# A change to a kernel

A Trainium2 kernel in raw Bass. Each change is traced through the code before it is run; then its result is given, and at the end why.

## The inputs

From the reference program:

~~~python
kernel_name = 'mk_conv_preact_d4_conv_nchw2048_r2_3e54d6'
~~~

The reference program's inputs, by name, type and shape:

~~~text
x: float32 [4, 1024, 32, 32]
L0_conv_cfc_w: float32 [1024, 3]
L0_conv_bn_w: float32 [1024]
L0_conv_bn_b: float32 [1024]
L1_conv_cfc_w: float32 [1024, 3]
L1_conv_bn_w: float32 [1024]
L1_conv_bn_b: float32 [1024]
L2_conv_cfc_w: float32 [1024, 3]
L2_conv_bn_w: float32 [1024]
L2_conv_bn_b: float32 [1024]
L3_conv_conv_w: float32 [1024, 1024, 1, 9]
L3_conv_conv_b: float32 [1024]
L3_conv_prelu_a: float32 []
~~~

## The kernel

This version passes the check below. Parts that the changes do not touch are left out, as marked.

~~~python
import concourse.bass as bass
from concourse import mybir
from contextlib import ExitStack
import itertools
def gated_norm_and_column_scan_kernel(nc, x_cols, w_t, gate_params, conv_bias, prelu_slope, out_cols):
    fp32 = mybir.dt.float32
    fp32r = mybir.dt.float32r
    bf16 = mybir.dt.bfloat16
    fp16 = mybir.dt.float16
    i32 = mybir.dt.int32
    ALU = mybir.AluOpType
    ACT = mybir.ActivationFunctionType
    AX = mybir.AxisListType
    P, CT, COLS, NH = x_cols.shape
    N = 4
    H = NH // N
    C = CT * P
    PIX = H * COLS
    LAYERS = gate_params.shape[1]
    GROUP = C // 32
    NSTAT = 3
    MEDIAN_RANK = C * NSTAT // 2 - 1
    GN_EPS = 1e-5
    FIRST_PULL, FIRST_SPAN = 0.703952253, 2.38924456
    THIRD = 0.375
    BN_DIV = 1.0 / (1.0 + 1e-5) ** 0.5
    HALF = C // 2
    STEPS = 2 * (COLS - 1)
    SEARCH_LO, SEARCH_WIDTH = -149 / 256, 2.0
    MARKS = 8
    SHARES = P // (N * MARKS)
    ROUNDS = 8
    STEP = [SEARCH_WIDTH / MARKS ** (k + 1) for k in range(ROUNDS)]
    MARKED = N * MARKS
    TERMS = MARKED + 2
    VALUES = NSTAT * CT
    EACH = VALUES // SHARES // 2 * P
    COUNT_LIMIT = 2 * MEDIAN_RANK + 0.5 - SHARES * EACH
    BIG = 1e30
    COPY_COL = COLS - 4
    WARM_UPS = 16
    ctx = ExitStack()
    with ctx:
        def sb(name, shape, dt=fp32):
            return ctx.enter_context(nc.sbuf_tensor(name, shape, dt))
        def pb(name, shape, dt=fp32):
            return ctx.enter_context(nc.psum_tensor(name, shape, dt))
        def sem(name):
            return ctx.enter_context(nc.semaphore(name))
        x_sb = sb("x_sb", [P, CT, COLS, NH])
        pairing = ExitStack()
        pairs = pairing.enter_context(nc.sbuf_tensor("pairs", [P, 4 * C + P], fp32))
# ... lines 53 to 55 left out
        w_raw = landing.enter_context(nc.sbuf_tensor("w_raw", [P, CT, C], fp32))
# ... lines 57 to 59 left out
        ident = sb("ident", [P, P])
        a_scale = sb("a_scale", [P, N, CT])
        a_shift = sb("a_shift", [P, N, CT])
        g_scale = sb("g_scale", [P, N, CT])
        g_shift = sb("g_shift", [P, N, CT])
# ... lines 65 to 69 left out
        def tmp(name, shape, dt=fp32):
            return scratch.enter_context(nc.sbuf_tensor(name, shape, dt))
# ... lines 72 to 76 left out
        cent = tmp("cent", [P, 1 + NSTAT, N, CT])
        grown = tmp("grown", [P, 2, N, CT])
        unit = tmp("unit", [P, N, NSTAT, CT])
        tall = tmp("tall", [P, N, NSTAT, CT])
        cube = tmp("cube", [P, N, NSTAT + 1, CT])
        below_flags = tmp("below_flags", [P, EACH], mybir.dt.uint8)
        params = tmp("params", [P, LAYERS, NSTAT + 2, CT])
        group_ones = tmp("group_ones", [P, P])
        ones_bf = tmp("ones_bf", [P, P], bf16)
        ones = tmp("ones", [P, P])
        eights = tmp("eights", [P, P // MARKS])
        places = tmp("places", [P, P // MARKS])
        own = tmp("own", [P, 2 * N])
        cells = tmp("cells", [P, 2 * MARKED])
        cell_once = tmp("cell_once", [P, TERMS], fp16)
        cell_twice = tmp("cell_twice", [P, TERMS], fp16)
        last_once = tmp("last_once", [P, 2, N, MARKS + 1], fp16)
        last_twice = tmp("last_twice", [P, 2, N, MARKS + 1], fp16)
        next_rank = tmp("next_rank", [P, 2, N, MARKS + 1], bf16)
        last_moves = tmp("last_moves", [P, 2, N, MARKS + 1])
        floors = tmp("floors", [P, 2, N])
        lo_by_image = tmp("lo_by_image", [P, N])
        below = tmp("below", [P, ROUNDS], fp16)
        balance = tmp("balance", [P, ROUNDS], fp16)
        spread = tmp("spread", [P, 2, N, VALUES])
        tops = tmp("tops", [P, 2 * N])
        middle = tmp("middle", [2 * N, 1])
        fold = tmp("fold", [2 * N, N])
        rstd = tmp("rstd", [P, 2, N, CT])
        var = tmp("var", [P, 2, N, CT])
        t1 = tmp("t1", [P, 2, N, CT])
        t2 = tmp("t2", [P, 2, N, CT])
        gate = tmp("gate", [P, N, CT])
        grow = tmp("grow", [P, N, CT])
        pull = tmp("pull", [P, N, CT])
        scaled = tmp("scaled", [P, N, CT])
        pulled = tmp("pulled", [P, N, CT])
        scratch.close()
        s_hi = sb("s_hi", [P, CT, NH], fp32r)
# ... lines 116 to 120 left out
        ps_values = spreading.enter_context(nc.psum_tensor("ps_values", [P, 2 * 512], fp32))
        spreading.close()
        ps_prods = pb("ps_prods", [P, 2 * HALF])
        ps_prod = [ps_prods[:, c * HALF:(c + 1) * HALF] for c in range(2)]
        ps_turns = pb("ps_turns", [P, 2 * 512])
        ps_turn = [ps_turns[:, r * 512:(r + 1) * 512] for r in range(2)]
        ps_below = pb("ps_below", [P, 2 * 512])
        ps_group = pb("ps_group", [P, 512])
        ps_pair = ps_group[:, 0:2 * N * CT]
        ps_means = ps_group[:, N * CT:2 * N * CT]
        ps_cells = [ps_group[:, 128 + 64 * r:128 + 64 * r + TERMS] for r in range(2)]
        ps_last = ps_group[:, 256:256 + 2 * N * (MARKS + 1)]
        ps_second = pb("ps_second", [P, 512])
        ps_var = ps_second[:, 0:N * CT]
        ps_mid = ps_second[:, 64:64 + P]
        ps_med = ps_second[:, 256:256 + N]
        ps_lows = ps_second[:, 384:384 + N]
        ps_warm = ps_below[:, 0:512]
        x_loaded = [[sem(f"x_loaded{ct}_{b}") for b in range(2)] for ct in range(CT)]
        act_summed = sem("act_summed")
# ... lines 141 to 152 left out
        dve_link = sem("dve_link")
        means_asked = sem("means_asked")
        means_given = sem("means_given")
        vars_asked = sem("vars_asked")
        vars_given = sem("vars_given")
        consts_ready = sem("consts_ready")
        unit_ready = sem("unit_ready")
        dve_copied = sem("dve_copied")
        act_copied = sem("act_copied")
        pool_copied = sem("pool_copied")
        x_back = sem("x_back")
        spread_low = sem("spread_low")
        spread_high = sem("spread_high")
        thr_ready = sem("thr_ready")
        lows_given = sem("lows_given")
        lo_ready = sem("lo_ready")
        act_counted = sem("act_counted")
        dve_counted = sem("dve_counted")
        cells_counted = sem("cells_counted")
        floors_ready = sem("floors_ready")
        tops_ready = sem("tops_ready")
        tops_turned = sem("tops_turned")
# ... lines 175 to 201 left out
        W_THIRDS = 3 * CT
        MASKS = 4
        CONSTS = 11 + 2 * (ROUNDS - 1)
        def w_third(tile, q):
            return tile[:, q // 3, q % 3 * C // 3:(q % 3 + 1) * C // 3]
        def over_rows(v, cts=CT):
            return v[:, :, :].rearrange("p n c -> p c n").unsqueeze(3).broadcast_to([P, cts, N, H])
        def column(w, ct0=0, cts=CT):
            return x_sb[:, ct0:ct0 + cts, bass.ds(w, 1), :].rearrange("p c w m -> p c (w m)")
        def by_image(col):
            return col.rearrange("p c (n h) -> p c n h", n=N)
        waste = [t[:, :].rearrange("p (w h) -> p w h", w=COLS) for t in (ps_prods, ps_turns)]
        def vector_images(ct):
            return N if ct == CT - 1 else 0
        SUMMED = range(1, CT - 1)
# ... lines 217 to 220 left out
        def copies(k):
            pair = x_sb[:, k, COPY_COL:COPY_COL + 2, :].rearrange("p w m -> p (w m)")
            each = unit[:, :, k, :].rearrange("p n c -> p c n").unsqueeze(3).broadcast_to([P, CT, N, MARKS])
            return pair.rearrange("p (c n j) -> p c n j", n=N, j=MARKS), each
        def copied(t):
            return x_sb[:, t // 2, COPY_COL + t % 2, :]
        moves = stage[:, HALF:HALF + ROUNDS * TERMS].rearrange("p (k t) -> p k t", k=ROUNDS)
# ... lines 228 to 233 left out
        def _(sp):
            for ct in range(CT):
                for b in range(2):
                    cols = slice(b * COLS // 2, (b + 1) * COLS // 2)
                    sp.dma_start(x_sb[:, ct, cols, :], x_cols[:, ct, cols, :]).then_inc(x_loaded[ct][b], 16)
            for ct in range(CT):
                sp.dma_start(w_raw[:, ct, :], w_t[:, ct, :]).then_inc(w_loaded[ct], 16)
            sp.wait_ge(spread_high, LAYERS)
            sp.dma_start(x_sb[:, :, COPY_COL:COLS, :], x_cols[:, :, COPY_COL:COLS, :]).then_inc(x_back, 16)
            sp.wait_ge(state_ready, 4)
            sp.dma_start(stage_col, x_cols[:, :, COLS - 1, :]).then_inc(x_again, 16)
            with sp.Fori(0, COLS - 2) as b:
                w = COLS - 1 - b
                sp.compute_val(w)
                sp.wait_ge(out_ready, b + 1)
                sp.dma_start(stage_col, x_cols[:, :, bass.ds(w - 1, 1), :].rearrange("p c w m -> p c (w m)"))\
                    .then_inc(x_again, 16)
                sp.dma_start(out_cols[bass.ds(w, 1)].rearrange("w p (c m) -> p c (w m)", c=CT), column(w))\
                    .then_inc(out_stored, 16)
            sp.wait_ge(out_ready, COLS - 1)
            sp.dma_start(out_cols[1].rearrange("p (c m) -> p c m", c=CT), column(1)).then_inc(out_stored, 16)
            for q in range(4):
                pair = slice(2 * q, 2 * q + 2)
                sp.wait_ge(column_added, (STEPS - 1) * 4 + q + 5)
                sp.dma_start(out_cols[0].rearrange("p (c m) -> p c m", c=CT)[:, pair, :], column(0, 2 * q, 2))\
                    .then_inc(out_stored, 16)
            sp.wait_ge(out_stored, (COLS + 3) * 16)
        @block.gpsimd
        def _(pool):
            pool.memset(ident[:, :], 0.0).then_inc(masks_started, 1)
            pool.memset(group_ones[:, :], 1.0 / GROUP).then_inc(masks_started, 1)
            pool.memset(ones_bf[:, :], 1.0).then_inc(masks_ready, 1)
            pool.memset(ones[:, :], 1.0).then_inc(masks_ready, 1)
            pool.wait_ge(masks_started, 2)
            pool.affine_select(out=ident[:, :], in_=ident[:, :], compare_op=ALU.not_equal, fill=1.0,
                               base=0, pattern=[[-1, P]], channel_multiplier=1).then_inc(masks_ready, 1)
            quads = P // GROUP
            by_group = group_ones[:, :].rearrange("p (q c) -> p q c", q=quads)
# ... lines 272 to 281 left out
            pool.affine_select(out=eights[:, :], in_=eights[:, :], compare_op=ALU.is_ge, fill=0.0,
                               base=0, pattern=[[-MARKS, P // MARKS]], channel_multiplier=1).then_inc(masks_started, 1)
            pool.iota(places[:, :], [[-MARKS, P // MARKS]], base=1, channel_multiplier=1,
                      allow_small_or_imprecise_dtypes=True).then_inc(masks_started, 1)
            pool.wait_ge(masks_started, 6)
            pool.affine_select(out=eights[:, :], in_=eights[:, :], compare_op=ALU.is_ge, fill=0.0,
# ... lines 288 to 303 left out
            for t in (cell_once, cell_twice):
                pool.memset(t[:, MARKED:TERMS], 0.0).then_inc(consts_ready, 1)
            for t in (last_once, last_twice, next_rank):
                pool.memset(t[:, :, :, :], 0.0).then_inc(masks_started, 1)
            pool.memset(last_moves[:, :, :, :], STEP[-1]).then_inc(consts_ready, 1)
            pool.wait_ge(masks_started, started + 5)
            by_mark = cells[:, 0:MARKED].rearrange("p (n j) -> p n j", n=N)
            for t, weight in ((cell_once, 1.0), (cell_twice, 2.0)):
                pool.tensor_scalar(t[:, 0:MARKED], cells[:, 0:MARKED], weight, 0.0, ALU.mult, ALU.add)\
                    .then_inc(consts_ready, 1)
            for t, weight in ((last_once, 1.0), (last_twice, 2.0)):
                for u in range(2):
                    pool.tensor_scalar(t[:, u, :, 0:MARKS], by_mark, weight, 0.0, ALU.mult, ALU.add)\
                        .then_inc(consts_ready, 1)
            pool.memset(next_rank[:, 1, :, 0:MARKS], -2.0 / P).then_inc(consts_ready, 1)
            pool.tensor_scalar(moves[:, 0, MARKED:MARKED + 1], places[:, 0:1], STEP[0], SEARCH_LO, ALU.mult, ALU.add)\
                .then_inc(consts_ready, 1)
            for k in range(ROUNDS - 1):
                pool.tensor_scalar(moves[:, k, 0:MARKED].rearrange("p (n j) -> p n j", n=N),
                                   own[:, 0:N].unsqueeze(2).broadcast_to([P, N, MARKS]), STEP[k], 0.0,
                                   ALU.mult, ALU.add).then_inc(consts_ready, 1)
                pool.tensor_scalar(moves[:, k, MARKED + 1:TERMS], places[:, 0:1], STEP[k + 1] - STEP[k], 0.0,
                                   ALU.mult, ALU.add).then_inc(consts_ready, 1)
            firsts = ident[:, 0:MARKED].rearrange("p (n j) -> p n j", n=N)[:, :, 0]
            pool.tensor_scalar(ident_mean, ident[:, :], 1.0 / PIX, 0.0, ALU.mult, ALU.add).then_inc(scale_ready, 1)
            for ct in SUMMED:
                for b in range(2):
                    pool.wait_ge(x_loaded[ct][b], 16)
                    if ct - SUMMED[0] >= 2:
                        pool.wait_ge(pairs_read, 2 * (ct - SUMMED[0] - 2) + b + 1)
# ... lines 334 to 338 left out
            pool.tensor_scalar(neg_slope[:, :], slope[:, :], -1.0, 0.0, ALU.mult, ALU.add).then_inc(folded, 1)
            for layer in range(LAYERS):
                pool.tensor_scalar(params[:, layer, NSTAT, :], params[:, layer, NSTAT, :], BN_DIV, 0.0,
                                   ALU.mult, ALU.add).then_inc(folded, 1)
                pool.wait_ge(folded, 2 * layer + 3)
                pool.tensor_tensor(params[:, layer, 0:NSTAT, :], params[:, layer, 0:NSTAT, :],
                                   params[:, layer, NSTAT, :].unsqueeze(1).broadcast_to([P, NSTAT, CT]),
                                   ALU.mult).then_inc(folded, 1)
            pool.wait_ge(consts_ready, CONSTS)
            w_thirds = iter(range(W_THIRDS))
            def split_low():
                for q in itertools.islice(w_thirds, 1):
                    pool.wait_ge(w_hi_done, q // 3 + 1)
                    pool.tensor_tensor(w_third(w_lo, q), w_third(w_raw, q), w_third(w_hi, q).bitcast(fp32), ALU.subtract)\
                        .then_inc(w_lo_done, 1)
            for layer in range(LAYERS):
                pool.wait_ge(unit_ready, 2 * layer + 2)
                pool.tensor_copy(*copies(2)).then_inc(pool_copied, 1)
                pool.wait_ge(spread_high, layer + 1)
                split_low()
                for k in range(1, ROUNDS):
                    pool.wait_ge(thr_ready, layer * (ROUNDS - 1) + k)
                    if k == ROUNDS - 1:
                        pool.tensor_scalar(lo_by_image[:, :], firsts, moves[:, k, MARKED:MARKED + 1], 0.0,
                                           ALU.mult, ALU.add).then_inc(lo_ready, 1)
                    split_low()
        @block.scalar
        def _(act):
            act.dma_start(params[:, :, :, :], gate_params).then_inc(params_loaded, 16)
            act.dma_start(bias[:, :], conv_bias).then_inc(params_loaded, 16)
            act.dma_start(slope[:, :], prelu_slope.partition_broadcast(P)).then_inc(params_loaded, 16)
            act.wait_ge(masks_ready, 2)
            act.activation(ps_prods[0:2 * N, 0:1], ones[0:2 * N, 0:1], ACT.Sigmoid).then_inc(act_summed, 1)
            passes = 1
            def plane_sum(plane, func, out, **affine):
                nonlocal passes
                if passes >= 2:
                    act.wait_ge(act_summed, passes - 1)
                act.activation(waste[passes % 2][:, 0:plane.shape[1], :], plane, func,
                               accum_out=out, **affine).then_inc(act_summed, 1)
                passes += 1
            def plane_of(n, ct):
                return x_sb[:, ct, :, n * H:(n + 1) * H]
            for ct in range(CT - 1):
                for b in range(2):
# ... lines 384 to 398 left out
            def split_high(count):
                for ct in itertools.islice(w_tiles, count):
                    act.wait_ge(w_loaded[ct], 16)
                    act.activation(w_hi[:, ct, :], w_raw[:, ct, :], ACT.Copy).then_inc(w_hi_done, 1)
            def count_signs(layer, k):
                with nc.allow_low_precision(reason="whole numbers up to 384 are exact in float16"):
                    act.activation(act_signs, ps_halves[0], ACT.Sign, bias=moves[:, k, MARKED:MARKED + 1], scale=-1.0,
                                   accum_out=balance[:, k:k + 1]).then_inc(act_counted, 1)
            split_high(3)
            act.wait_ge(consts_ready, CONSTS)
            for layer in range(LAYERS):
                act.wait_ge(unit_ready, 2 * layer + 1)
                act.activation(*copies(1), ACT.Copy).then_inc(act_copied, 1)
                act.wait_ge(spread_low, layer + 1)
                if layer > 0:
                    act.wait_ge(act_counted, layer * ROUNDS)
                count_signs(layer, 0)
                for k in range(1, ROUNDS):
                    act.wait_ge(thr_ready, layer * (ROUNDS - 1) + k)
                    act.wait_ge(act_counted, layer * ROUNDS + k)
                    count_signs(layer, k)
                act.wait_ge(logits_ready, layer + 1)
# ... lines 421 to 424 left out
            def copy_raw(i, c, r, bank=None):
                half = slice(r * 256, r * 256 + 256)
                act.wait_ge(column_added, i * 4 + (2 * c + r + 3))
                act.activation(act_buf[:, half], ps_prod[c if bank is None else bank][:, half], ACT.Copy)                    .then_inc(raw_copied, 1)
            def biased_sides(i, c, r):
                act.wait_ge(transposed, i * 4 + (2 * c + r + 1))
# ... lines 431 to 460 left out
        def _(pe):
            pe.wait_ge(masks_ready, MASKS)
            pe.wait_ge(consts_ready, CONSTS)
            def keep_warm(count, bank):
                for _ in range(count):
                    pe.matmul(bank[:, :], ones_bf[:, :], ones_bf[:, :].unsqueeze(1).broadcast_to([P, 4, P]), start=True, stop=True)
# ... lines 467 to 479 left out
            keep_warm(11, ps_warm)
            flat = "p n c -> p (n c)"
            for layer in range(LAYERS + 1):
                pe.wait_ge(means_asked, layer + 1)
                if layer == 0:
                    pe.matmul(ps_means, group_ones[:, :], cent[:, 1, :, :].rearrange(flat), start=True, stop=True)\
                        .then_inc(means_given, 1)
                    keep_warm(2, ps_warm)
                    pe.wait_ge(vars_asked, 1)
                    pe.matmul(ps_var, group_ones[:, :], cent[:, 0, :, :].rearrange(flat), start=True, stop=True)\
                        .then_inc(vars_given, 1)
                else:
                    pe.matmul(ps_pair, group_ones[:, :], grown[:, :, :, :].rearrange("p a n c -> p (a n c)"),
                              start=True, stop=True).then_inc(means_given, 1)
                if layer == LAYERS:
                    break
                if layer > 0:
                    keep_warm(6, ps_warm)
                keep_warm(8, ps_warm)
                for t in range(2 * NSTAT):
# ... lines 500 to 503 left out
                    elif t == 4:
                        pe.wait_ge(pool_copied, layer + 1)
                    last = pe.transpose(ps_halves[t // NSTAT][:, t % NSTAT * P:(t % NSTAT + 1) * P], copied(t), ident[:, :])
                    if t == NSTAT - 1:
                        last.then_inc(spread_low, 1)
                last.then_inc(spread_high, 1)
                def over_lanes(counts, k):
                    return counts[:, k:k + 1].broadcast_to([P, P])
                for k in range(ROUNDS - 1):
                    keep_warm(2, ps_warm)
                    pe.wait_ge(act_counted, layer * ROUNDS + k + 1)
                    pe.matmul(ps_cells[k % 2], over_lanes(balance, k), cell_once[:, :], start=True, stop=False)
                    pe.wait_ge(dve_counted, layer * ROUNDS + k + 1)
                    pe.matmul(ps_cells[k % 2], over_lanes(below, k), cell_twice[:, :], start=False, stop=True)\
                        .then_inc(cells_counted, 1)
                k = ROUNDS - 1
                pe.wait_ge(lo_ready, layer + 1)
                pe.matmul(ps_lows, ones[:, :], lo_by_image[:, :], start=True, stop=True).then_inc(lows_given, 1)
                both = "p u n j -> p (u n j)"
                pe.matmul(ps_last, ones_bf[:, :], next_rank[:, :, :, :].rearrange(both), start=True, stop=False)
                pe.wait_ge(act_counted, layer * ROUNDS + k + 1)
                pe.matmul(ps_last, over_lanes(balance, k), last_once[:, :, :, :].rearrange(both), start=False, stop=False)
                pe.wait_ge(dve_counted, layer * ROUNDS + k + 1)
                pe.matmul(ps_last, over_lanes(below, k), last_twice[:, :, :, :].rearrange(both), start=False, stop=True)\
                    .then_inc(floors_ready, 1)
                keep_warm(2, ps_warm)
                pe.wait_ge(tops_ready, layer + 1)
                pe.matmul(ps_mid[0:2 * N, 0:P], tops[:, :], ident[:, :], start=True, stop=True)\
                    .then_inc(tops_turned, 1)
                keep_warm(1, ps_warm)
                pe.wait_ge(median_ready, layer + 1)
                pe.matmul(ps_med, middle[:, 0:1].broadcast_to([2 * N, P]), fold[:, :], start=True, stop=True)\
                    .then_inc(median_spread, 1)
                keep_warm(5, ps_warm)
            pe.wait_ge(w_lo_done, W_THIRDS)
            for _ in range(WARM_UPS):
                pe.matmul(ps_warm, w_hi[:, 0, 0:P], w_hi[:, 0, 0:HALF], start=True, stop=True)
            def unit_products(c, k, between=None, part=None, low=None):
                cols = slice(0, HALF) if part is None else slice(part * 256, part * 256 + 256)
                out = ps_prod[0 if part else c][:, cols]
                w_cols = slice(c * HALF + cols.start, c * HALF + cols.stop)
                pe.matmul(out, s_hi[:, k, :], w_hi[:, k, w_cols], start=(k == 0), stop=False)
                if between:
                    between()
                pe.matmul(out, s_hi[:, k, :], w_lo[:, k, w_cols], start=False, stop=False)
                if low:
                    low()
                return pe.matmul(out, s_lo[:, k, :], w_hi[:, k, w_cols],
                                 start=False, stop=(k == CT - 1))
            def turn(r, copies):
                pe.wait_ge(raw_copied, copies)
                for j in range(2):
                    q = 2 * r + j
                    last = pe.transpose(ps_turn[r][:, j * P:(j + 1) * P], act_buf[:, q * P:(q + 1) * P], ident[:, :])
                last.then_inc(transposed, 1)
# ... lines 559 to 641 left out
        def _(dve):
            links = [0]
            def mark(ins):
                links[0] += 1
                ins.then_inc(dve_link, 1)
                return links[0]
            def after(count):
                dve.wait_ge(dve_link, count)
            def link(ins):
                after(mark(ins))
            def rsqrt_seed(out, a):
                return dve.tensor_scalar(out.bitcast(i32), a.bitcast(i32), -0.5, float(0x5F1FFFF9), ALU.mult, ALU.add)
            def rsqrt_steps(out, a, u, v):
                link(dve.scalar_tensor_tensor(v, u, -THIRD * FIRST_PULL, a, ALU.mult, ALU.mult))
                link(dve.scalar_tensor_tensor(out, v, THIRD * FIRST_PULL * FIRST_SPAN, out, ALU.add, ALU.mult))
                link(dve.tensor_tensor(u, out, out, ALU.mult))
                link(dve.scalar_tensor_tensor(v, u, -1.0 / THIRD ** 2, a, ALU.mult, ALU.mult))
                link(dve.scalar_tensor_tensor(u, v, 10.0 / 3.0, v, ALU.add, ALU.mult))
                link(dve.scalar_tensor_tensor(out, u, 5.0, out, ALU.add, ALU.mult))
            group_var, plane_var = var[:, 0, :, :], var[:, 1, :, :]
            group_rstd, plane_rstd = rstd[:, 0, :, :], rstd[:, 1, :, :]
            def plane_tops(ct, cols, out):
                return dve.tensor_reduce(out, x_sb[:, ct, cols, :].rearrange("p w (n h) -> p n w h", n=N), AX.XY, ALU.max)
            def plane_means(ct):
                first = vector_images(ct)
                dve.wait_ge(pairs_read, 2 * (ct - SUMMED[0]) + 2)
                dve.tensor_reduce(mean_var[:, first:N, ct, 0],
                                  ps_sums[ct % 2].rearrange("p (w n h) -> p n w h", w=4, n=N)[:, first:N, :, :],
                                  AX.XY, ALU.add).then_inc(means_summed, 1)
            for ct in range(CT):
# ... lines 672 to 688 left out
            dve.wait_ge(act_summed, act_passes)
            dve.tensor_copy(cent[:, 1, :, :], mean_var[:, :, :, 0]).then_inc(means_asked, 1)
            halves = mark(dve.tensor_tensor(cent[:, 2, :, :], half_max[:, 0, :, :], half_max[:, 1, :, :], ALU.max))
            dve.tensor_scalar(plane_var, mean_var[:, :, :, 1], PIX / (PIX - 1.0), 1e-30, ALU.mult, ALU.max)
# ... lines 693 to 696 left out
            def layer_constants():
                dve.memset(a_scale[:, :, :], 1.0)
                dve.memset(a_shift[:, :, :], 0.0)
                dve.wait_ge(masks_ready, MASKS)
                dve.wait_ge(consts_ready, CONSTS)
                dve.wait_ge(params_loaded, 48)
                dve.wait_ge(folded, 2 * LAYERS + 2)
                added = mark(dve.tensor_tensor(fold[:, :], ident[0:2 * N, 0:N], ident[0:2 * N, N:2 * N], ALU.add))
                dve.tensor_copy(cube[:, :, NSTAT, :],
                                params[:, 0, NSTAT + 1, :].unsqueeze(1).broadcast_to([P, N, CT]))
                after(added)
                dve.tensor_scalar(fold[:, :], fold[:, :], -0.5, None, ALU.mult)
            def first_norm():
                dve.wait_ge(means_given, 1)
                means = ps_means.rearrange("p (n c) -> p n c", n=N)
                link(dve.tensor_tensor(cent[:, 1:3, :, :], cent[:, 1:3, :, :],
                                       means.unsqueeze(1).broadcast_to([P, 2, N, CT]), ALU.subtract))
                link(dve.tensor_tensor(t2[:, 0, :, :], cent[:, 1, :, :], cent[:, 1, :, :], ALU.mult))
                dve.scalar_tensor_tensor(cent[:, 0, :, :], plane_var, (PIX - 1.0) / PIX, t2[:, 0, :, :],
                                         ALU.mult, ALU.add).then_inc(vars_asked, 1)
                dve.tensor_scalar(pull[:, :, :], means, -1.0, None, ALU.mult)
                layer_constants()
                dve.wait_ge(vars_given, 1)
                link(dve.tensor_scalar(group_var.rearrange("p n c -> p (n c)"), ps_var, GN_EPS, None, ALU.add))
                both = "p a n c -> p (a n c)"
                out, a, u, v = (t[:, :, :, :].rearrange(both) for t in (rstd, var, t1, t2))
                link(rsqrt_seed(out, a))
                link(dve.tensor_tensor(u, out, out, ALU.mult))
                rsqrt_steps(out, a, u, v)
                link(dve.tensor_tensor(cent[:, 3, :, :], plane_var, plane_rstd, ALU.mult))
            def next_norm(layer):
                by_two = grow[:, :, :].unsqueeze(1).broadcast_to([P, 2, N, CT])
                link(dve.tensor_tensor(grow[:, :, :], gate[:, :, :], group_rstd, ALU.mult))
                link(dve.scalar_tensor_tensor(grown[:, :, :, :], by_two, 1.0, cent[:, 0:2, :, :], ALU.add, ALU.mult))
                dve.scalar_tensor_tensor(grown[:, 0, :, :], grow[:, :, :], 1.0, grown[:, 0, :, :], ALU.add, ALU.mult)\
                    .then_inc(means_asked, 1)
                dve.tensor_tensor(pulled[:, :, :], pull[:, :, :], grow[:, :, :], ALU.mult)
                link(dve.tensor_tensor(scaled[:, :, :], a_scale[:, :, :], grow[:, :, :], ALU.mult))
                dve.tensor_tensor(pull[:, :, :], pull[:, :, :], pulled[:, :, :], ALU.add)
                link(dve.scalar_tensor_tensor(cent[:, 2:4, :, :], by_two, 1.0, cent[:, 2:4, :, :], ALU.add, ALU.mult))
                dve.wait_ge(means_given, layer + 1)
                squares, means = (ps_pair.rearrange("p (a n c) -> p a n c", a=2, n=N)[:, a, :, :] for a in range(2))
                one, two = t1[:, 0, :, :], t2[:, 0, :, :]
                done = mark(dve.tensor_scalar(two, means, 1.0, None, ALU.mult))
                dve.tensor_tensor(pull[:, :, :], pull[:, :, :], means, ALU.subtract)
                after(done)
                done = mark(dve.scalar_tensor_tensor(one, two, -1.0, two, ALU.mult, ALU.mult))
                if layer < LAYERS:
                    dve.tensor_tensor(cent[:, 1, :, :], grown[:, 1, :, :], means, ALU.subtract)
                after(done)
                done = mark(dve.scalar_tensor_tensor(group_var, one, GN_EPS, squares, ALU.add, ALU.add))
                if layer < LAYERS:
                    dve.tensor_tensor(cent[:, 2, :, :], cent[:, 2, :, :], means, ALU.subtract)
                after(done)
                done = mark(rsqrt_seed(group_rstd, group_var))
                dve.tensor_tensor(a_scale[:, :, :], a_scale[:, :, :], scaled[:, :, :], ALU.add)
                after(done)
                done = mark(dve.tensor_tensor(one, group_rstd, group_rstd, ALU.mult))
                dve.tensor_tensor(a_shift[:, :, :], a_shift[:, :, :], pulled[:, :, :], ALU.add)
                after(done)
                rsqrt_steps(group_rstd, group_var, one, two)
            def median(layer):
                values = unit[:, :, :, :].rearrange("p n k c -> p n (k c)")
                dve.wait_ge(spread_high, layer + 1)
                for k in range(ROUNDS):
                    if k > 0:
                        dve.wait_ge(thr_ready, layer * (ROUNDS - 1) + k)
                    with nc.allow_low_precision(reason="whole numbers up to 384 are exact in float16"):
                        dve.tensor_scalar(below_flags[:, :], ps_halves[1], moves[:, k, MARKED:MARKED + 1], 0.0,
                                          ALU.is_lt, ALU.add, accum_out=below[:, k:k + 1]).then_inc(dve_counted, 1)
                    if k < ROUNDS - 1:
                        if layer > 0 and k == 0:
                            dve.tensor_tensor(t1[:, 0, :, :], cent[:, 1, :, :], cent[:, 1, :, :], ALU.mult)
                        if layer > 0 and k == 1:
                            dve.scalar_tensor_tensor(t2[:, 0, :, :], cent[:, 3, :, :], (PIX - 1.0) / PIX,
                                                     cent[:, 3, :, :], ALU.mult, ALU.mult)
                        if layer > 0 and k == 2:
                            dve.tensor_tensor(cent[:, 0, :, :], t1[:, 0, :, :], t2[:, 0, :, :], ALU.add)
                        dve.wait_ge(cells_counted, layer * (ROUNDS - 1) + k + 1)
                        dve.scalar_tensor_tensor(moved, ps_cells[k % 2], COUNT_LIMIT, moves[:, k, :],
                                                 ALU.is_le, ALU.mult,
                                                 accum_out=moves[:, k + 1, MARKED:MARKED + 1]).then_inc(thr_ready, 1)
                dve.wait_ge(lows_given, layer + 1)
                link(dve.tensor_scalar(last_moves[:, :, :, MARKS], ps_lows.unsqueeze(1).broadcast_to([P, 2, N]),
                                       -STEP[-1], None, ALU.add))
                dve.wait_ge(floors_ready, layer + 1)
                link(dve.scalar_tensor_tensor(last_moved, ps_last.rearrange("p (u n j) -> p u n j", u=2, n=N),
                                              COUNT_LIMIT, last_moves[:, :, :, :], ALU.is_le, ALU.mult))
                link(dve.tensor_reduce(floors[:, :, :], last_moved, AX.X, ALU.add))
                each = values.unsqueeze(1).broadcast_to([P, 2, N, VALUES])
                link(dve.tensor_tensor(spread[:, :, :, :], each,
                                       floors[:, :, :].unsqueeze(3).broadcast_to([P, 2, N, VALUES]), ALU.is_lt))
                link(dve.scalar_tensor_tensor(spread[:, :, :, :], spread[:, :, :, :], -BIG, each,
                                              ALU.mult, ALU.subtract))
                dve.tensor_reduce(tops[:, :].rearrange("p (u n) -> p u n", u=2),
                                  spread[:, :, :, :], AX.X, ALU.max)\
                    .then_inc(tops_ready, 1)
                dve.wait_ge(tops_turned, layer + 1)
                dve.tensor_reduce(middle[:, :], ps_mid[0:2 * N, 0:P], AX.X, ALU.max).then_inc(median_ready, 1)
                dve.wait_ge(median_spread, layer + 1)
            for layer in range(LAYERS):
                if layer == 0:
                    first_norm()
                else:
                    dve.tensor_copy(cube[:, :, NSTAT, :],
                                    params[:, layer, NSTAT + 1, :].unsqueeze(1).broadcast_to([P, N, CT]))
                    next_norm(layer)
                dve.tensor_tensor(unit[:, :, 0:2, :].rearrange("p n k c -> p k n c"), cent[:, 1:3, :, :],
                                  group_rstd.unsqueeze(1).broadcast_to([P, 2, N, CT]), ALU.mult).then_inc(unit_ready, 1)
                dve.tensor_tensor(unit[:, :, 2, :], cent[:, 3, :, :], group_rstd, ALU.mult).then_inc(unit_ready, 1)
                dve.wait_ge(unit_ready, 2 * layer + 1)
                dve.tensor_copy(*copies(0)).then_inc(dve_copied, 1)
                median(layer)
                flat = "p n k c -> p n (k c)"
                link(dve.tensor_tensor(tall[:, :, :, :].rearrange(flat), unit[:, :, :, :].rearrange(flat),
                                       ps_med.unsqueeze(2).broadcast_to([P, N, VALUES]), ALU.subtract))
                dve.tensor_tensor(cube[:, :, 0:NSTAT, :], tall[:, :, :, :], tall[:, :, :, :], ALU.mult)
                weights = params[:, layer, 0:NSTAT, :].unsqueeze(1).broadcast_to([P, N, NSTAT, CT])
                link(dve.tensor_tensor(tall[:, :, :, :], tall[:, :, :, :], weights, ALU.mult))
                link(dve.tensor_tensor(cube[:, :, 0:NSTAT, :], cube[:, :, 0:NSTAT, :], tall[:, :, :, :], ALU.mult))
                dve.tensor_reduce(gate[:, :, :], cube[:, :, :, :].rearrange("p n k c -> p n c k"), AX.X, ALU.add)\
                    .then_inc(logits_ready, 1)
                dve.wait_ge(gates_ready, layer + 1)
            next_norm(LAYERS)
            dve.tensor_tensor(g_scale[:, :, :], a_scale[:, :, :], group_rstd, ALU.mult)
            link(dve.tensor_tensor(g_shift[:, :, :], pull[:, :, :], group_rstd, ALU.mult))
            def norm_column(w, count):
                dve.tensor_tensor(by_image(column(w)), by_image(column(w)), over_rows(g_scale), ALU.mult)\
                    .then_inc(norm_scaled, 1)
                dve.wait_ge(norm_scaled, count + 1)
                dve.tensor_tensor(by_image(column(w)), by_image(column(w)), over_rows(g_shift), ALU.add)\
                    .then_inc(norm_ready, 1)
            def state_high(pair, ct0, nth):
                dve.wait_ge(column_added, nth)
                dve.tensor_scalar(s_hi[:, ct0:ct0 + 2, :], pair, 1.0, None, ALU.mult)\
                    .then_inc(hi_written, 1)
            def state_low(pair, ct0, nth):
                dve.wait_ge(hi_written, nth - 4)
                dve.tensor_tensor(s_lo[:, ct0:ct0 + 2, :], pair,
                                  s_hi[:, ct0:ct0 + 2, :].bitcast(fp32), ALU.subtract).then_inc(state_ready, 1)
            def scan_step(i, w, last=False):
                for c in range(2):
                    def add_above(r):
                        y = act_buf[:, r * 256:(r + 1) * 256].rearrange("p (c m) -> p c m", c=2)
                        col = column(w, 4 * c + 2 * r, 2)
                        dve.wait_ge(biased, i * 4 + (2 * c + r + 1))
                        dve.scalar_tensor_tensor(col, y, 0.0, col, ALU.max, ALU.add).then_inc(above_added, 1)
                    def add_below(r):
                        below = ps_below[:, r * 512:r * 512 + 256].rearrange("p (c m) -> p c m", c=2)
                        col = column(w, 4 * c + 2 * r, 2)
                        dve.wait_ge(above_added, i * 4 + (2 * c + r + 1))
                        dve.wait_ge(negated, i * 4 + (2 * c + r + 1))
                        dve.scalar_tensor_tensor(col, below, neg_slope[:, 0:1], col, ALU.mult, ALU.add)\
                            .then_inc(column_added, 1)
# ... lines 851 to 863 left out
            def gated_column(nth):
                dve.wait_ge(x_again, nth * 16)
                dve.tensor_tensor(by_image(stage_col), by_image(stage_col), over_rows(a_scale), ALU.mult)\
                    .then_inc(out_scaled, 1)
                dve.wait_ge(out_scaled, nth)
                dve.tensor_tensor(by_image(stage_col), by_image(stage_col), over_rows(a_shift), ALU.add)\
                    .then_inc(out_shifted, 1)
            def output_column(w, nth, pairs):
                dve.wait_ge(state_ready, pairs)
                dve.wait_ge(out_shifted, nth)
                dve.tensor_tensor(column(w), column(w), stage_col, ALU.add).then_inc(out_ready, 1)
# ... lines 875 to 922 left out
def kernel(x, L0_conv_cfc_w, L0_conv_bn_w, L0_conv_bn_b, L1_conv_cfc_w, L1_conv_bn_w, L1_conv_bn_b,
# ... lines 924 to 942 left out
    args = [nc.dram_tensor(name, a.shape, mybir.dt.from_np(a.dtype), kind="ExternalInput").ap()
            for name, a in arrays.items()]
    out = nc.dram_tensor("out_cols", (w, p, ct * n * h), mybir.dt.float32, kind="ExternalOutput").ap()
# ... lines 946 to 949 left out
~~~

## The check

Each version is built for the chip and then run in the instruction-level simulator with its race detector on. The run must end, and the outputs must be finite and agree with the reference within bounds. A version can fail by a data race, a semaphore race, a deadlock, NaN or inf, wrong values, a read of memory that it has not written, or a refusal by the build. The simulator fills memory that was never written with NaN and refuses most reads of bytes that still belong to an earlier tile. The race detector takes semaphore waits and drains, with what follows from them, as order. Queue order serves between TensorE's matmuls and transposes, except in the row-tile case below; on another engine it does not order a compute instruction's write after an earlier compute instruction's read, whatever the distance. It also counts as data races, when nothing orders them, two engines on one PSUM bank and 32-partition quadrant, reads included; two matmuls from different row tiles of one tiling mode into one bank and quadrant; and two Pool instructions in which different Q7 cores both read or both write the same 16 partitions, the cores being counted from each operand's start partition. A wait on an engine's compute instruction covers its earlier compute instructions. Most reads of SBUF or PSUM bytes last written under another tensor's name are refused, padding included.

## Change 1, to the kernel above

~~~diff
--- before.py
+++ after.py
@@ -22,7 +22,10 @@
     MEDIAN_RANK = C * NSTAT // 2 - 1
     GN_EPS = 1e-5
     FIRST_PULL, FIRST_SPAN = 0.703952253, 2.38924456
-    THIRD = 0.375
+    ROOT_SCALE = -(0.375 * FIRST_PULL ** 5) ** (1.0 / 7.0)
+    ROOT_SPAN = -ROOT_SCALE * FIRST_SPAN
+    ROOT_UNIT = ROOT_SCALE ** 3 / FIRST_PULL ** 2
+    ROOT_LINEAR, ROOT_CONST = -10.0 / 3.0 * ROOT_UNIT, 5.0 * ROOT_UNIT ** 2
     BN_DIV = 1.0 / (1.0 + 1e-5) ** 0.5
     HALF = C // 2
     STEPS = 2 * (COLS - 1)
@@ -95,7 +98,6 @@
         next_rank = tmp("next_rank", [P, 2, N, MARKS + 1], bf16)
         last_moves = tmp("last_moves", [P, 2, N, MARKS + 1])
         floors = tmp("floors", [P, 2, N])
-        lo_by_image = tmp("lo_by_image", [P, N])
         below = tmp("below", [P, ROUNDS], fp16)
         balance = tmp("balance", [P, ROUNDS], fp16)
         spread = tmp("spread", [P, 2, N, VALUES])
@@ -126,7 +128,6 @@
         ps_turn = [ps_turns[:, r * 512:(r + 1) * 512] for r in range(2)]
         ps_below = pb("ps_below", [P, 2 * 512])
         ps_group = pb("ps_group", [P, 512])
-        ps_pair = ps_group[:, 0:2 * N * CT]
         ps_means = ps_group[:, N * CT:2 * N * CT]
         ps_cells = [ps_group[:, 128 + 64 * r:128 + 64 * r + TERMS] for r in range(2)]
         ps_last = ps_group[:, 256:256 + 2 * N * (MARKS + 1)]
@@ -165,7 +166,6 @@
         spread_high = sem("spread_high")
         thr_ready = sem("thr_ready")
         lows_given = sem("lows_given")
-        lo_ready = sem("lo_ready")
         act_counted = sem("act_counted")
         dve_counted = sem("dve_counted")
         cells_counted = sem("cells_counted")
@@ -324,7 +324,6 @@
                                    ALU.mult, ALU.add).then_inc(consts_ready, 1)
                 pool.tensor_scalar(moves[:, k, MARKED + 1:TERMS], places[:, 0:1], STEP[k + 1] - STEP[k], 0.0,
                                    ALU.mult, ALU.add).then_inc(consts_ready, 1)
-            firsts = ident[:, 0:MARKED].rearrange("p (n j) -> p n j", n=N)[:, :, 0]
             pool.tensor_scalar(ident_mean, ident[:, :], 1.0 / PIX, 0.0, ALU.mult, ALU.add).then_inc(scale_ready, 1)
             for ct in SUMMED:
                 for b in range(2):
@@ -358,9 +357,6 @@
                 split_low()
                 for k in range(1, ROUNDS):
                     pool.wait_ge(thr_ready, layer * (ROUNDS - 1) + k)
-                    if k == ROUNDS - 1:
-                        pool.tensor_scalar(lo_by_image[:, :], firsts, moves[:, k, MARKED:MARKED + 1], 0.0,
-                                           ALU.mult, ALU.add).then_inc(lo_ready, 1)
                     split_low()
         @block.scalar
         def _(act):
@@ -489,8 +485,11 @@
                     pe.matmul(ps_var, group_ones[:, :], cent[:, 0, :, :].rearrange(flat), start=True, stop=True)\
                         .then_inc(vars_given, 1)
                 else:
-                    pe.matmul(ps_pair, group_ones[:, :], grown[:, :, :, :].rearrange("p a n c -> p (a n c)"),
-                              start=True, stop=True).then_inc(means_given, 1)
+                    pe.matmul(ps_means, group_ones[:, :], grown[:, 1, :, :].rearrange(flat), start=True, stop=True)\
+                        .then_inc(means_given, 1)
+                    pe.wait_ge(vars_asked, layer + 1)
+                    pe.matmul(ps_var, group_ones[:, :], grown[:, 0, :, :].rearrange(flat), start=True, stop=True)\
+                        .then_inc(vars_given, 1)
                 if layer == LAYERS:
                     break
                 if layer > 0:
@@ -517,10 +516,12 @@
                     pe.matmul(ps_cells[k % 2], over_lanes(below, k), cell_twice[:, :], start=False, stop=True)\
                         .then_inc(cells_counted, 1)
                 k = ROUNDS - 1
-                pe.wait_ge(lo_ready, layer + 1)
-                pe.matmul(ps_lows, ones[:, :], lo_by_image[:, :], start=True, stop=True).then_inc(lows_given, 1)
                 both = "p u n j -> p (u n j)"
                 pe.matmul(ps_last, ones_bf[:, :], next_rank[:, :, :, :].rearrange(both), start=True, stop=False)
+                firsts = ident[:, 0:MARKED].rearrange("p (n j) -> p n j", n=N)[:, :, 0]
+                pe.wait_ge(thr_ready, layer * (ROUNDS - 1) + k)
+                pe.matmul(ps_lows, moves[:, k, MARKED:MARKED + 1].broadcast_to([P, P]), firsts, start=True, stop=True)\
+                    .then_inc(lows_given, 1)
                 pe.wait_ge(act_counted, layer * ROUNDS + k + 1)
                 pe.matmul(ps_last, over_lanes(balance, k), last_once[:, :, :, :].rearrange(both), start=False, stop=False)
                 pe.wait_ge(dve_counted, layer * ROUNDS + k + 1)
@@ -651,13 +652,18 @@
                 after(mark(ins))
             def rsqrt_seed(out, a):
                 return dve.tensor_scalar(out.bitcast(i32), a.bitcast(i32), -0.5, float(0x5F1FFFF9), ALU.mult, ALU.add)
-            def rsqrt_steps(out, a, u, v):
-                link(dve.scalar_tensor_tensor(v, u, -THIRD * FIRST_PULL, a, ALU.mult, ALU.mult))
-                link(dve.scalar_tensor_tensor(out, v, THIRD * FIRST_PULL * FIRST_SPAN, out, ALU.add, ALU.mult))
-                link(dve.tensor_tensor(u, out, out, ALU.mult))
-                link(dve.scalar_tensor_tensor(v, u, -1.0 / THIRD ** 2, a, ALU.mult, ALU.mult))
-                link(dve.scalar_tensor_tensor(u, v, 10.0 / 3.0, v, ALU.add, ALU.mult))
-                link(dve.scalar_tensor_tensor(out, u, 5.0, out, ALU.add, ALU.mult))
+            unit_marks = [0]
+            def root_first(a, u, v):
+                link(dve.scalar_tensor_tensor(v, u, ROOT_SCALE, a, ALU.mult, ALU.mult))
+                return mark(dve.scalar_tensor_tensor(u, v, ROOT_SPAN, v, ALU.add, ALU.mult))
+            def root_base(out, v):
+                return mark(dve.scalar_tensor_tensor(out, v, ROOT_SPAN, out, ALU.add, ALU.mult))
+            def root_second(u, v):
+                return mark(dve.scalar_tensor_tensor(u, v, ROOT_SPAN, u, ALU.add, ALU.mult))
+            def root_sum(u, v):
+                return mark(dve.scalar_tensor_tensor(v, u, ROOT_LINEAR, u, ALU.add, ALU.mult))
+            def rooted(out, v, base):
+                return dve.scalar_tensor_tensor(out, v, ROOT_CONST, base, ALU.add, ALU.mult)
             group_var, plane_var = var[:, 0, :, :], var[:, 1, :, :]
             group_rstd, plane_rstd = rstd[:, 0, :, :], rstd[:, 1, :, :]
             def plane_tops(ct, cols, out):
@@ -722,20 +728,37 @@
                 out, a, u, v = (t[:, :, :, :].rearrange(both) for t in (rstd, var, t1, t2))
                 link(rsqrt_seed(out, a))
                 link(dve.tensor_tensor(u, out, out, ALU.mult))
-                rsqrt_steps(out, a, u, v)
-                link(dve.tensor_tensor(cent[:, 3, :, :], plane_var, plane_rstd, ALU.mult))
+                first = root_first(a, u, v)
+                based = root_base(out, v)
+                after(first)
+                second = root_second(u, v)
+                after(based)
+                dve.tensor_tensor(tall[:, :, 0:2, :].rearrange("p n k c -> p k n c"), cent[:, 1:3, :, :],
+                                  group_rstd.unsqueeze(1).broadcast_to([P, 2, N, CT]), ALU.mult)
+                after(second)
+                summed = root_sum(u, v)
+                based = mark(dve.tensor_tensor(cent[:, 3, :, :], plane_var, plane_rstd, ALU.mult))
+                after(summed)
+                unit_marks[0] = mark(rooted(unit[:, :, 0, :], t2[:, 0, :, :], tall[:, :, 0, :]))
+                rooted(unit[:, :, 1, :], t2[:, 0, :, :], tall[:, :, 1, :]).then_inc(unit_ready, 1)
+                after(based)
+                rooted(cent[:, 3, :, :], t2[:, 1, :, :], cent[:, 3, :, :])
+                link(rooted(group_rstd, t2[:, 0, :, :], group_rstd))
+                dve.tensor_tensor(unit[:, :, 2, :], cent[:, 3, :, :], group_rstd, ALU.mult).then_inc(unit_ready, 1)
             def next_norm(layer):
                 by_two = grow[:, :, :].unsqueeze(1).broadcast_to([P, 2, N, CT])
                 link(dve.tensor_tensor(grow[:, :, :], gate[:, :, :], group_rstd, ALU.mult))
-                link(dve.scalar_tensor_tensor(grown[:, :, :, :], by_two, 1.0, cent[:, 0:2, :, :], ALU.add, ALU.mult))
+                dve.scalar_tensor_tensor(grown[:, 1, :, :], grow[:, :, :], 1.0, cent[:, 1, :, :], ALU.add, ALU.mult)\
+                    .then_inc(means_asked, 1)
+                link(dve.scalar_tensor_tensor(grown[:, 0, :, :], grow[:, :, :], 1.0, cent[:, 0, :, :], ALU.add, ALU.mult))
                 dve.scalar_tensor_tensor(grown[:, 0, :, :], grow[:, :, :], 1.0, grown[:, 0, :, :], ALU.add, ALU.mult)\
-                    .then_inc(means_asked, 1)
+                    .then_inc(vars_asked, 1)
                 dve.tensor_tensor(pulled[:, :, :], pull[:, :, :], grow[:, :, :], ALU.mult)
                 link(dve.tensor_tensor(scaled[:, :, :], a_scale[:, :, :], grow[:, :, :], ALU.mult))
                 dve.tensor_tensor(pull[:, :, :], pull[:, :, :], pulled[:, :, :], ALU.add)
                 link(dve.scalar_tensor_tensor(cent[:, 2:4, :, :], by_two, 1.0, cent[:, 2:4, :, :], ALU.add, ALU.mult))
                 dve.wait_ge(means_given, layer + 1)
-                squares, means = (ps_pair.rearrange("p (a n c) -> p a n c", a=2, n=N)[:, a, :, :] for a in range(2))
+                squares, means = (t.rearrange("p (n c) -> p n c", n=N) for t in (ps_var, ps_means))
                 one, two = t1[:, 0, :, :], t2[:, 0, :, :]
                 done = mark(dve.tensor_scalar(two, means, 1.0, None, ALU.mult))
                 dve.tensor_tensor(pull[:, :, :], pull[:, :, :], means, ALU.subtract)
@@ -744,6 +767,7 @@
                 if layer < LAYERS:
                     dve.tensor_tensor(cent[:, 1, :, :], grown[:, 1, :, :], means, ALU.subtract)
                 after(done)
+                dve.wait_ge(vars_given, layer + 1)
                 done = mark(dve.scalar_tensor_tensor(group_var, one, GN_EPS, squares, ALU.add, ALU.add))
                 if layer < LAYERS:
                     dve.tensor_tensor(cent[:, 2, :, :], cent[:, 2, :, :], means, ALU.subtract)
@@ -754,7 +778,30 @@
                 done = mark(dve.tensor_tensor(one, group_rstd, group_rstd, ALU.mult))
                 dve.tensor_tensor(a_shift[:, :, :], a_shift[:, :, :], pulled[:, :, :], ALU.add)
                 after(done)
-                rsqrt_steps(group_rstd, group_var, one, two)
+                first = root_first(group_var, one, two)
+                based = root_base(group_rstd, two)
+                after(first)
+                second = root_second(one, two)
+                after(based)
+                if layer < LAYERS:
+                    dve.tensor_tensor(tall[:, :, 0:2, :].rearrange("p n k c -> p k n c"), cent[:, 1:3, :, :],
+                                      group_rstd.unsqueeze(1).broadcast_to([P, 2, N, CT]), ALU.mult)
+                else:
+                    dve.tensor_tensor(scaled[:, :, :], a_scale[:, :, :], group_rstd, ALU.mult)
+                after(second)
+                summed = root_sum(one, two)
+                if layer < LAYERS:
+                    dve.tensor_tensor(tall[:, :, 2, :], cent[:, 3, :, :], group_rstd, ALU.mult)
+                else:
+                    dve.tensor_tensor(pulled[:, :, :], pull[:, :, :], group_rstd, ALU.mult)
+                after(summed)
+                if layer < LAYERS:
+                    unit_marks[0] = mark(rooted(unit[:, :, 0, :], two, tall[:, :, 0, :]))
+                    rooted(unit[:, :, 1, :], two, tall[:, :, 1, :]).then_inc(unit_ready, 1)
+                    rooted(unit[:, :, 2, :], two, tall[:, :, 2, :]).then_inc(unit_ready, 1)
+                else:
+                    rooted(g_scale[:, :, :], two, scaled[:, :, :])
+                    link(rooted(g_shift[:, :, :], two, pulled[:, :, :]))
             def median(layer):
                 values = unit[:, :, :, :].rearrange("p n k c -> p n (k c)")
                 dve.wait_ge(spread_high, layer + 1)
@@ -801,11 +848,10 @@
                     dve.tensor_copy(cube[:, :, NSTAT, :],
                                     params[:, layer, NSTAT + 1, :].unsqueeze(1).broadcast_to([P, N, CT]))
                     next_norm(layer)
-                dve.tensor_tensor(unit[:, :, 0:2, :].rearrange("p n k c -> p k n c"), cent[:, 1:3, :, :],
-                                  group_rstd.unsqueeze(1).broadcast_to([P, 2, N, CT]), ALU.mult).then_inc(unit_ready, 1)
-                dve.tensor_tensor(unit[:, :, 2, :], cent[:, 3, :, :], group_rstd, ALU.mult).then_inc(unit_ready, 1)
-                dve.wait_ge(unit_ready, 2 * layer + 1)
+                after(unit_marks[0])
                 dve.tensor_copy(*copies(0)).then_inc(dve_copied, 1)
+                if layer > 0:
+                    link(rooted(group_rstd, t2[:, 0, :, :], group_rstd))
                 median(layer)
                 flat = "p n k c -> p n (k c)"
                 link(dve.tensor_tensor(tall[:, :, :, :].rearrange(flat), unit[:, :, :, :].rearrange(flat),
@@ -818,8 +864,6 @@
                     .then_inc(logits_ready, 1)
                 dve.wait_ge(gates_ready, layer + 1)
             next_norm(LAYERS)
-            dve.tensor_tensor(g_scale[:, :, :], a_scale[:, :, :], group_rstd, ALU.mult)
-            link(dve.tensor_tensor(g_shift[:, :, :], pull[:, :, :], group_rstd, ALU.mult))
             def norm_column(w, count):
                 dve.tensor_tensor(by_image(column(w)), by_image(column(w)), over_rows(g_scale), ALU.mult)\
                     .then_inc(norm_scaled, 1)
~~~

### Trace

1. The diff, hunk by hunk.
- Constants: `THIRD` goes; `ROOT_SCALE`, `ROOT_SPAN`, `ROOT_UNIT`, `ROOT_LINEAR`, `ROOT_CONST` come.
- `lo_by_image`, `ps_pair` and `lo_ready` go, with Pool's `firsts` and its k = 7 `tensor_scalar`.
- PE norm: one matmul into `ps_pair` becomes two, into `ps_means` (bank of `ps_group`) and `ps_var` (bank of `ps_second`), the second behind `vars_asked`.
- PE median end: the `ps_last` opening matmul now stands first; the `ps_lows` matmul takes `moves` and `firsts` after a wait on `thr_ready`.
- DVE: `rsqrt_steps` becomes `root_*` pieces and `rooted`; `first_norm` and `next_norm` write `unit` through `tall`.
- Layer loop: `after(unit_marks[0])`, then `copies(0)`, then a late `rooted(group_rstd, ...)`. `g_scale` and `g_shift` move into `next_norm`.

2. Does the new root arithmetic equal the old? Let q = a·y², F = `FIRST_PULL`, S = `FIRST_SPAN`, R = |`ROOT_SCALE`|. Then v = -Rq, u = -R²(S-q)q, base = R(S-q)y, and the second step gives u = -R³(S-q)²q. With z = Fy(S-q) and w = a·z², u = U·w, where U = `ROOT_UNIT`. `root_sum` gives U²(w² - 10w/3). `rooted` gives U²(w² - 10w/3 + 5)·R·z/F. Since R⁷ = 0.375·F⁵, the factor U²R/F is 0.375, which is the old polynomial. The unary minus applies after the power, so no complex number appears. The values agree.

3. `first_norm` order. `root_first` links its first operation; `root_base` reads v while `root_second` waits on `first`; `after(based)` precedes the first write of `tall`. `after(second)` precedes `root_sum`, and its wait also covers `root_base`'s read of v. `after(summed)` covers the `tall` write, which was issued before `root_sum`. `cent[:, 3]` is marked `based` and awaited before its in-place `rooted`. The link on `group_rstd` covers both factors of `unit[:, :, 2, :]`. Every operand here is written under its own name before it is read.

4. `unit_ready` in layer 0: the `unit` 1 write makes it 1 and the `unit` 2 write makes it 2. Activation's `copies(1)` waits for 1 and Pool's `copies(2)` for 2. `copies(0)` waits on `unit_marks[0]`. The counts stay at two per layer, all from DVE.

5. PE norm for layer 1: DVE adds to `means_asked` after `grown[:, 1]` and to `vars_asked` after the second write of `grown[:, 0]`; PE waits for 2 each time. Could the `ps_var` write meet DVE's read of `ps_means`? The first is in `ps_second`, the second in `ps_group`, so the banks differ. DVE reads `squares` only after `dve.wait_ge(vars_given, layer + 1)`. No cycle: PE gives the means before it waits for the variances, and DVE asks for both before it waits.

6. The new `ps_lows` matmul. `moves[:, 7, 32:33].broadcast_to([P, P])` is a stationary operand with a zero step, as `over_lanes` already is; `firsts` has 4 columns with step 8. The product sums threshold·identity over partitions 0, 8, 16, 24, so it gives each image's threshold on all lanes, as before. `moves` column 32 of round 7 is written by DVE's `accum_out` at k = 6, and `thr_ready` ≥ 7 covers that in layer 0.

7. The removed wait. Formerly `pe.wait_ge(lo_ready, layer + 1)` stood in front of both the `ps_lows` and the `ps_last` matmul. `lo_ready` came from Pool after `thr_ready` had reached 7·layer + 7, that is after DVE's k = 6 read of `ps_cells[0]`. What now stands between that read and the first `ps_last` matmul?

8. Layer 0 by hand, ROUNDS = 8. At k = 0 PE adds 1 to `cells_counted` for bank half 0, and DVE reads `ps_cells[0]` after that. At k = 3 PE waits for `act_counted` ≥ 4 and `dve_counted` ≥ 4; the DVE count for round 3 comes after `thr_ready` ≥ 3, so DVE's earlier `ps_cells` read is finished. These middle trips are guarded.

At k = 6 the closing matmul into `ps_cells[0]` (columns 128 to 161 of `ps_group`) brings `cells_counted` to 7. The loop ends. PE's next instruction is `pe.matmul(ps_last, ones_bf[:, :], next_rank..., start=True, stop=False)`, into columns 256 to 327 of the same `ps_group`. `ps_group` is [P, 512] in fp32, 2 KiB, exactly one bank. The new `pe.wait_ge(thr_ready, ...)` with value 7 is placed after this matmul.

On DVE, `dve.wait_ge(cells_counted, 7)` releases `dve.scalar_tensor_tensor(moved, ps_cells[0], ...)` at that moment. It reads `ps_group` on all four quadrants while PE writes it on all four. The columns differ, but the Trainium skill's PSUM page states that disjoint columns of one bank and quadrant still collide, and the check counts such a pair as a data race.

9. Does anything else order this pair? The matmul's operands `ones_bf` and `next_rank` are constants covered by `consts_ready`. No `keep_warm` stands between, and it would order nothing against DVE. The waits on `act_counted` and `dve_counted` ≥ 8 follow the matmul. The pair is unordered in each layer.

10. `next_norm` tail. `tall[:, :, 2, :]` is written after `summed` was marked, and carries no mark. `after(summed)` therefore does not cover it. `rooted(unit[:, :, 2, :], two, tall[:, :, 2, :])` reads it with two DVE instructions between and no wait. The final call has the same shape: `pulled` is written after `summed` and read for `g_shift`. The skill's VectorE page says the pipeline flush does not make a same-engine read after write safe. It also reports that one intervening operation removed the staleness measured, so values may come out right, but no wait orders the pair. It is met at layer 1 at the earliest.

11. The remaining place: the late `rooted(group_rstd, ...)` is linked before `median` rewrites `t2[:, 0]` at k = 1, and `grow` of the next layer reads the finished value. That closes.

12. Weighing: nothing points to a deadlock, wrong arithmetic or an unwritten read. The bank conflict on `ps_group` between the `ps_last` opening matmul and DVE's last `ps_cells` read comes first, in layer 0, and follows from the removed wait on every schedule; the unguarded reads of `tall` and `pulled` come later. The forecast is a data race.

Verdict before the run: it fails with a data race (chance of passing: 3 in 100).

### Result

The version failed with a data race.

~~~text
PsumBankConflict: PSUM bank conflict (core 0): DVE READ(ps_group) and the earlier PE WRITE(ps_group) both use PSUM bank 6, partitions 0-31, and nothing orders them: the earlier instruction is PE instruction #92 and engine DVE is only synchronized with PE instructions through #91.
Prior Instruction I-744 :  PE Matmult out=[dt.float32@ps_group_set+256:[[512, 128], [1, 72]]] in=[dt.bfloat16@next_rank_set:[[72, 128], [1, 72]], dt.bfloat16@ones_bf_set:[[128, 128], [1, 128]]] start_tensor_calc=True stop_tensor_calc=False tile_size=(128, 128) tile_position=(0, 0) 
Current Instruction I-1544 : DVE TensorScalarPtr wait:S[cells_counted]>=7 out=[dt.float32@cells_set:[[64, 128], [1, 34]], dt.float32@stage_set+782:[[1024, 128], [1, 1]]] in=[dt.float32@ps_group_set+128:[[512, 128], [1, 34]], 1534.5, dt.float32@stage_set+716:[[1024, 128], [1, 34]]] op0=AluOpType.is_le reverse0=False op1=AluOpType.mult reverse1=False apply_transpose=False is_tensor_scalar_addr=False is_scalar_tensor_tensor=True is_tensor_tensor_scan=False negate_second_output=False  update:S[thr_ready]++1
~~~

## Trying a fix

Step 8 found it: PE instruction #92 opens `ps_last` at column 256, while DVE, released by `cells_counted` at 7, reads `ps_cells[0]` at column 128 of bank 6. `thr_ready` must be awaited first. Step 10's reads of `tall` and `pulled` also need a covering mark.

~~~diff
--- before.py
+++ after.py
@@ -518,7 +518,7 @@
                 k = ROUNDS - 1
                 both = "p u n j -> p (u n j)"
+                pe.wait_ge(thr_ready, layer * (ROUNDS - 1) + k)
                 pe.matmul(ps_last, ones_bf[:, :], next_rank[:, :, :, :].rearrange(both), start=True, stop=False)
                 firsts = ident[:, 0:MARKED].rearrange("p (n j) -> p n j", n=N)[:, :, 0]
-                pe.wait_ge(thr_ready, layer * (ROUNDS - 1) + k)
                 pe.matmul(ps_lows, moves[:, k, MARKED:MARKED + 1].broadcast_to([P, P]), firsts, start=True, stop=True)\
                     .then_inc(lows_given, 1)
@@ -792,7 +792,7 @@
                 summed = root_sum(one, two)
                 if layer < LAYERS:
-                    dve.tensor_tensor(tall[:, :, 2, :], cent[:, 3, :, :], group_rstd, ALU.mult)
+                    summed = mark(dve.tensor_tensor(tall[:, :, 2, :], cent[:, 3, :, :], group_rstd, ALU.mult))
                 else:
-                    dve.tensor_tensor(pulled[:, :, :], pull[:, :, :], group_rstd, ALU.mult)
+                    summed = mark(dve.tensor_tensor(pulled[:, :, :], pull[:, :, :], group_rstd, ALU.mult))
                 after(summed)
                 if layer < LAYERS:
~~~

The wait for `thr_ready` at 7·layer + 7 now puts DVE's last `ps_cells[0]` read before the first `ps_last` matmul. DVE needs nothing from that matmul to raise the count, so no cycle arises. The later `summed` marks cover `root_sum` and the products in `tall` and `pulled`; the extra `dve_link` counts stay in program order. A fault hidden in the left-out lines remains the main risk. Chance of passing: 88 in 100.

The patched version passed the check.

The run confirms that the two hunks together pass; the patched version was not run on a chip. Moving the wait cures the PSUM fault and gives up the overlap of the opening `ps_last` matmul with DVE's last `ps_cells` read. Neither hunk was tested alone. The `summed` hunk also holds back `unit` 0, `unit` 1 and `g_scale`, which need neither product. The worry about left-out lines did not come true.

## Why change 1 failed

Before the change, `pe.wait_ge(lo_ready, layer + 1)` protected the opening `ps_last` matmul, because Pool raised `lo_ready` only after DVE's last `ps_cells` read. The Trainium skill's PSUM page and the check state the deciding rule: a TensorE write and a VectorE read of one bank and quadrant need order, even at disjoint columns. On a chip an overlap in time raises `PSUM_COLLISION` and mostly gives the reader wrong data.

The trace in hindsight. The forecast was right, by the real cause. Steps 7 to 9 decided it: the removed wait on `lo_ready`, then k = 6 by hand.

In step 8's k = 3 trip, one reason is incomplete: the opening matmul stands before the `dve_counted` wait. What guards it is `act_counted`, since `count_signs` also follows `thr_ready` ≥ 3.

The failing run stopped before step 10's second fault. The code bears it out: neither `tall[:, :, 2, :]` nor `pulled` carried a mark, with two instructions between write and read in the first case and one in the second. The patched version takes `summed` from these later writes, so `after(summed)` orders both pairs.

To carry over. When a wait is removed or moved behind another matmul, list every later instruction it stood in front of and check what still orders each one: against conflicting accesses to the same bytes and, in PSUM, against another engine's accesses to the same bank and quadrant, even at disjoint columns.
